# A change to a kernel

A Trainium2 kernel in raw Bass. Each change is traced through the code before it is run; then its result is given, and at the end why.

## The inputs

From the reference program:

~~~python
kernel_name = 'mk_metaformer_d1_conv_nhwc256_r2_9c6d52'
~~~

The reference program's inputs, by name, type and shape:

~~~text
x: float32 [1, 256, 64, 128]
L0_conv_protein_pair: float32 [1, 256, 256, 64]
L0_conv_compound_pair: float32 [1, 64, 64, 64]
L0_conv_z_mask: float32 [1, 256, 64, 1]
L0_conv_ln_w: float32 [128]
L0_conv_ln_b: float32 [128]
L0_conv_lnc_w: float32 [64]
L0_conv_lnc_b: float32 [64]
L0_conv_gate_w: float32 [128, 64]
L0_conv_gate_b: float32 [64]
L0_conv_lin_w: float32 [128, 64]
L0_conv_lin_b: float32 [64]
L0_conv_eg_w: float32 [128, 128]
L0_conv_eg_b: float32 [128]
L0_conv_as_w: float32 [64, 128]
L0_conv_as_b: float32 [128]
L0_ffn_Wr: float32 [128, 8]
L0_ffn_br: float32 [8]
L0_ffn_ln_g: float32 [8, 128]
L0_ffn_ln_b: float32 [8, 128]
L0_ffn_W1: float32 [8, 128, 512]
L0_ffn_b1: float32 [8, 512]
L0_ffn_W2: float32 [8, 512, 128]
L0_ffn_b2: float32 [8, 128]
~~~

## The kernel

This version passes the check below. Parts that the changes do not touch are left out, as marked.

~~~python
import numpy as np
import concourse.bass as bass
from concourse import mybir
from contextlib import ExitStack
f32 = mybir.dt.float32
bf16 = mybir.dt.bfloat16
ALU = mybir.AluOpType
ACT = mybir.ActivationFunctionType
AX = mybir.AxisListType
P = 128
NP, NC, E, C = 256, 64, 128, 64
IC = NP // P
TG = 4
GROUPS = IC * NC // TG
GH = GROUPS // IC
# ... lines 16 to 18 left out
NE, D, H = 8, 128, 512
HC = H // P
NL = NE - 1
NG = 2 * NL
N = NP * NC
RB = 2
TR = RB * P
CAP = N + TR
# ... lines 27 to 29 left out
ROWS = NL * CAP + TR
SCALE = 16.0
ROW = D + 8
# ... lines 33 to 43 stand in the diff
u32 = mybir.dt.uint32
def pipeline(eng, count, unroll, stages, depth=2, before=None, after=None):
    longest = max(max(lag) if isinstance(lag, tuple) else lag for lag, _ in stages)
    peel = -(-(longest + depth) // unroll)
    def step(n, u, top):
        for lag, stage in stages:
            if isinstance(lag, tuple):
                at_work = [not isinstance(n, int) or 0 <= n - l < top for l in lag]
                if any(at_work):
                    stage(n, u, at_work)
                continue
            if isinstance(n, int) and not 0 <= n - lag < top:
                continue
            stage(n - lag, (u - lag) % unroll)
    for n in range(peel * unroll):
        if before and n % unroll == 0:
            before(n)
        step(n, n % unroll, count)
    if after:
        assert after[0] >= count - 1
    with eng.Fori(peel, count // unroll) as t:
        if before:
            before(t * unroll)
        for u in range(unroll):
            step(t * unroll + u, u, count)
    if after and after[0] == count - 1:
        after[1]()
    for n in range(count, count + longest):
        if before and n % unroll == 0:
            before(n)
        step(n, n % unroll, count)
        if after and after[0] == n:
            after[1]()
def wait_reuse(eng, sem, n, depth, base=0):
    if isinstance(n, int) and n < depth:
        if base:
            eng.wait_ge(sem, base)
        return
    eng.wait_ge(sem, n + (base - depth + 1))
def two_lists(eng, stages, before=None):
# ... lines 84 to 103 left out
def build(nc, x, pp, cp, z_mask, ln_w, ln_b, lnc_w, lnc_b, gate_w, gate_b, lin_w, lin_b, eg_w, eg_b,
          as_w, as_b, Wr, br, ffn_g, ffn_b, W1, b1, W2, b2, out, g_dram, row_dram, row2_dram):
    with ExitStack() as ctx:
        def sb(name, shape, dt=f32):
            return ctx.enter_context(nc.sbuf_tensor(name, shape, dt))
# ... lines 109 to 112 left out
        AB = ABz[:, NC:NC + IC * C * NC].rearrange("p (h c j) -> p h c j", h=IC, c=C)
        ABT = sb("ABT", [P, C // 2, P])
        CPz = sb("CPz", [P, C, NC])
        B = sb("B", [P, NC, C])
        CPraw = B
# ... lines 118 to 140 stand in the diff
        xnm, xvv, xrs, xsh = (work[:, a:a + 64].rearrange("p (s t) -> p s t", s=4) for a in (5296, 5360, 5424, 5488))
        Mk = sb("Mk", [P, IC * NC])
        Wz = sb("Wz", [P, 2 * C + E])
        colv = sb("colv", [P, 8])
        asz = sb("asz", [P, 2, E])
        asr = AB[:, 0, 0:2, :].rearrange("p c j -> p (c j)")
        Wr_ident = sb("Wr_ident", [P, NE + P])
        Wrs = Wr_ident[:, 0:NE]
        ident = Wr_ident[:, NE:]
# ... lines 150 to 159 left out
        xk = ABTf[:, 0:2048].rearrange("p (s t e) -> p s t e", s=4, t=TG)
        L = work[:, 3072:3584].rearrange("p (j e) -> p j e", e=NE)
        M1, M2, S1, S2, DL, LT, PA, PB, PT, PID = range(10)
        idx = sb("idx", [P, NC], u32)
        tot = sb("tot", [P, NG], bf16)
        run = sb("run", [P, NG])
        IG = sb("IG", [P, NG])
# ... lines 167 to 171 left out
        tau = sb("tau", [P, 1])
        taui = work[:, 5608:5609].bitcast(i32)
        nti = work[:, 0:2 * NG].bitcast(i32).rearrange("p (v g) -> p v g", v=2)
# ... lines 175 to 186 stand in the diff
                self.oh = take(oh, NE * nj).rearrange("p (j e) -> p j e", e=NE)
                self.rank = take(rank, NG * nj).rearrange("p (g j) -> p g j", g=NG)
                self.ohp = take(ohp, NG * nj // 2).bitcast(bf16).rearrange("p (g j) -> p g j", g=NG)
# ... lines 190 to 195 stand in the diff
        W1s = flat[:, 8192:12288].rearrange("p (e h) -> p e h", e=NE)
        W2s = flat[:, 12288:16384].rearrange("p (e k d) -> p e k d", e=NE, k=HC)
        b1r = CPz[0:1, :, :].rearrange("p c j -> p (c j)")
        ABf = AB[:, :, :, :].rearrange("p h c j -> p (h c j)")
        b2s = ABf[0:1, 0:NE * D]
        b2p = ABf[0:1, 1024:2560].bitcast(bf16).rearrange("p (r n) -> p r n", r=3)
# ... lines 202 to 213 stand in the diff
        gbT = ABf[:, 3200:3216]
        Am = ABf[:, 3328:4352].rearrange("p (e m) -> p e m", e=NE)
        Hf = ABf[:, 0:2 * RB * H].rearrange("p (e q h) -> p e q h", e=2, q=2)
# ... lines 217 to 221 left out
        mean16 = ABf[0:1, 4352:4480]
        ps = [ctx.enter_context(nc.psum_tensor(f"ps{i}", [P, 512], f32)) for i in range(8)]
        S = {n: sem(n) for n in (
# ... lines 225 to 233 stand in the diff
        s = type("S", (), S)
        x_loaded = [sem(f"x_loaded{u}") for u in range(XS)]
        g_stored = [sem(f"g_stored{u}") for u in range(4)]
        g_loaded = [sem(f"g_loaded{u}") for u in range(4)]
        pp_loaded = [sem(f"pp_loaded{u}") for u in range(IC)]
        moved = [sem(f"moved{u}") for u in range(4)]
        scattered = sem("scattered")
        fw_loaded = sem("fw_loaded")
# ... lines 242 to 251 left out
        def _(sp):
# ... lines 253 to 257 left out
            def load_x(n, u):
# ... lines 259 to 265 left out
                if u % 4 == 0:
                    for q in range(2):
                        sp.dma_start(CPraw[q * C:(q + 1) * C, bass.ds(n * 2, 8), :],
                                     cpv[:, bass.ds(n * 2, 8), :]).then_inc(s.cp_loaded, 16)
            for n in range(GROUPS):
                load_x(n, n % XS)
            for h in range(IC):
                if h == 0:
                    for v in range(4):
                        sp.wait_ge(g_stored[v], 16 * (GROUPS // 4))
                else:
# ... lines 277 to 298 stand in the diff
                sp.dma_start(rows_of[NL * CAP:ROWS, :].rearrange("(p b) r -> p b r", b=RB), pad[:, :, 0:width]).then_inc(s.pads_out, 16)
            sp.wait_ge(s.cnt_done, 1)
            for v, (rows_of, width) in enumerate(lists):
                _, counts = nc.values_load_multi_w_load_instructions(nti[0:1, 1, v * NL:(v + 1) * NL], [mybir.EngineType.SP],
                                                                     min_val=0, max_val=N)
                for g in range(NL):
                    sp.dma_start(rows_of[bass.ds(counts[g] + g * CAP, TR), :].rearrange("(p b) r -> p b r", b=RB),
                                 pad[:, :, 0:width]).then_inc(s.pads_out, 16)
            sp.wait_ge(s.f_step, FSTEPS)
            for r in range(3):
                sp.dma_start(b2K[r:r + 1, :], b2p[:, r, :]).then_inc(s.b3f_dma, 16)
# ... lines 310 to 314 left out
            def load_tile(n, u, c, p):
# ... lines 316 to 321 left out
                rows_of, width = lists[p]
# ... lines 323 to 325 left out
        def _(pool):
# ... lines 327 to 337 left out
            pool.affine_select(out=ident[:, :], in_=ident[:, :], compare_op=ALU.not_equal, fill=1.0,
                               base=0, pattern=[[-1, P]], channel_multiplier=1).then_inc(s.p_setup, 1)
# ... lines 340 to 342 left out
            pool.affine_select(out=tri[:, :], in_=tri[:, :], compare_op=ALU.is_ge, fill=0.0,
                               base=-1, pattern=[[1, P]], channel_multiplier=-1).then_inc(s.p_setup, 1)
# ... lines 345 to 360 left out
            rs_x(0, 0)
            for n in range(GROUPS):
                if n % XB == 1 and n // XB + 1 < GROUPS // XB:
# ... lines 364 to 375 stand in the diff
                    if n >= 4:
                        pool.wait_ge(moved[n % 4], 16 * TG * (n // 4))
                    for j in range(TG * n, TG * (n + 1)):
                        pool.indirect_dma_start(row_dram, bass.IndirectOffsetOnAxis(ap=idx[:, j:j + 1], axis=0),
                                                rows[:, j, :], None).then_inc(moved[n % 4], 16)
                def set_keep(b):
                    pool.memset(choices[b].keep, 1.0).then_inc(s.keep_set, 1)
                    pool.wait_ge(s.keep_set, 2 * b + 1)
                    pool.memset(choices[b].keep[:, :, 0:1], 0.0).then_inc(s.keep_set, 1)
                def scatter(j0, j1):
                    for j in range(j0, j1):
# ... lines 387 to 394 stand in the diff
                        move_rows(g)
                    pool.wait_ge(s.blk_done, 2 * PAIRS)
                    set_keep(1)
                    set_keep(2)
# ... lines 399 to 413 stand in the diff
            last_row = pool.to_reg(ROWS - 1)
            def store_tile(n, u, c, p):
                pool.wait_ge(s.y_done, n + 1)
                pool.sem_inc(s.store_next, 1)
                for b in range(RB):
# ... lines 419 to 421 left out
                    else:
                        pool.indirect_dma_start(out_rows, bass.IndirectOffsetOnAxis(ap=Rw[:, u, b, TOK:TOK + 1].bitcast(u32), axis=0),
                                                Rw[:, u, b, 0:D], None, bounds_check=last_token, oob_is_err=False).then_inc(o_stored[u], 16)
# ... lines 425 to 428 left out
        def _(act):
            col = lambda a: a.rearrange("(p o) -> p o", o=1)
# ... lines 431 to 450 left out
            def norm_x(n, u):
# ... lines 452 to 455 left out
                for t in (2, 3):
                    c = u % XB * TG + t
                    i = act.activation(zh[:, u % 2, t, :], xr[:, u, t, :], ACT.Identity, bias=xsh[:, v, c:c + 1],
                                       scale=xrs[:, v, c:c + 1])
# ... lines 460 to 485 left out
            for h in range(IC):
                for m in range(C // 2 // 4):
                    act.wait_ge(s.abT_psum, h * 8 + m + 1)
# ... lines 489 to 495 stand in the diff
                                   ps[2 + m % 4][:, :].rearrange("p (c j) -> p c j", c=8), ACT.Copy).then_inc(s.blk_copied, 1)
                for q in range(PAIRS):
                    if q >= 4 or h:
                        act.wait_ge(s.blk_done, PAIRS * h + q - 3 if q >= 4 else PAIRS * h)
                    act.activation(ppc[:, q % 4, :, :, :], PPb[:, :, :].rearrange("p i (k c) -> p c k i", c=C)[:, 2 * q:2 * q + 2, :, :],
# ... lines 501 to 543 stand in the diff
                        a = act.activation(W2h[:, e, 0, :, :], W2s[:, e, :, :], ACT.Copy, scale=SCALE)
                    a.then_inc(s.w2_high, 1)
                    act.activation(mean16, meanw[0:1, :], ACT.Copy, scale=SCALE)
                    act.wait_ge(s.ft_setup, 1)
                    act.activation(gbT, ps[7][:, 0:2 * NE], ACT.Copy).then_inc(s.gb_kept, 1)
                    act.wait_ge(s.gb_kept, 1)
# ... lines 550 to 556 stand in the diff
            def xT_high(n, u, c, p):
                act.wait_ge(s.xT_psum, n + 1)
                act.activation(xTp[:, u % 5, 0, :], ps[u % 2][:, 0:TR], ACT.Copy).then_inc(s.xT_hi, 1)
# ... lines 560 to 572 left out
        def _(dve):
# ... lines 574 to 576 left out
            def stat_x(b):
                st, m = xstats, xmv
# ... lines 579 to 658 left out
            for q in range(2):
                lo, hi = q * C, (q + 1) * C
                dve.tensor_copy(CPz[lo:hi, q::2, :], CPraw[lo:hi, :, q::2].rearrange("k j c -> k c j")).then_inc(s.cp_done, 1)
            def choose(b):
                h, j0, j1 = BATCHES[b]
                nj, c = j1 - j0, choices[b]
                tails = [TAIL * b]
                def tail(i):
                    i.then_inc(s.tail, 1)
                    tails[0] += 1
                    dve.wait_ge(s.tail, tails[0])
# ... lines 670 to 680 stand in the diff
                    tail(dve.tensor_tensor(c.eqs, L[:, j0:j1, :], bc(c.m12[:, M1 + r, :]), ALU.is_equal))
                    tail(dve.tensor_tensor(c.eqs, c.eqs, k8, ALU.mult))
                    tail(dve.tensor_reduce(c.m12[:, S1 + r, :], c.eqs, AX.X, ALU.max))
# ... lines 684 to 695 left out
                for v, group in ((0, PT), (1, PID)):
                    i = dve.tensor_tensor(c.ohp[:, v * NL:(v + 1) * NL, :], c.m12[:, group, :].rearrange("p (o j) -> p o j", o=1).broadcast_to(lj),
                                          over(IG[:, v * NL:(v + 1) * NL], lj), ALU.is_equal)
# ... lines 699 to 714 stand in the diff
                if b == len(BATCHES) - 1:
                    dve.tensor_copy(nti[:, 1, :], run[:, :]).then_inc(s.cnt_done, 1)
# ... lines 717 to 720 left out
                if h:
                    for u in range(4):
                        dve.wait_ge(moved[u], 16 * NC // 4)
# ... lines 724 to 726 left out
                dve.wait_ge(s.w_given, b + 1)
                dve.tensor_scalar(rows[:, j0:j1, WLO:WHI + 1], rows[:, j0:j1, WLO:WHI + 1], 1.0 / SCALE, None, ALU.mult).then_inc(s.tail_done, 1)
# ... lines 729 to 801 stand in the diff
                i.then_inc(s.table, 1)
                steps[0] += 1
                dve.wait_ge(s.table, steps[0])
# ... lines 805 to 878 left out
        def _(pe):
# ... lines 880 to 898 left out
            def proj(n, u):
                pe.wait_ge(s.zT_copied, n + 1)
                wait_reuse(pe, s.ab_done, n, 2)
                for t in range(TG):
                    o = ps[2 + 2 * (u % 2) + t // 2][:, (t % 2) * 256:(t % 2) * 256 + 256]
                    i = pe.matmul(o, zT[:, u % 2, t, :], Wz[:, :], start=True, stop=True)
                i.then_inc(s.proj_done, 1)
# ... lines 906 to 912 stand in the diff
                for m in range(C // 2 // 4):
                    if h:
# ... lines 915 to 917 left out
                    if m < 2 and h:
                        pe.wait_ge(s.bT_copied, GH * h)
                    for a in range(4):
# ... lines 921 to 928 stand in the diff
                def beside_zeros(k, c, d):
                    at = NC + (k * C + c) * NC
# ... lines 931 to 933 left out
                for m in range(8):
                    if m >= 4:
                        pe.wait_ge(s.blk_copied, 8 * h + m - 3)
                    elif h:
                        pe.wait_ge(s.as_mul, GH * h)
                        pe.wait_ge(s.x1T_copied, GH * h)
                    for a in range(0, 8, 2):
# ... lines 941 to 943 left out
                        pe.wait_ge(s.pp_copied, PAIRS * h + c // 2 + 1)
                        for d in range(2):
# ... lines 946 to 997 stand in the diff
            def xT(n, u, c, p):
                if p:
# ... lines 1000 to 1062 left out
~~~

## The check

Each version is built for the chip and then run in the instruction-level simulator with its race detector on. The run must end, and the outputs must be finite and agree with the reference within bounds. A version can fail by a data race, a semaphore race, a deadlock, NaN or inf, wrong values, a read of memory that it has not written, or a refusal by the build. The simulator fills memory that was never written with NaN and refuses most reads of bytes that still belong to an earlier tile. The race detector takes semaphore waits and drains, with what follows from them, as order. Queue order serves between TensorE's matmuls and transposes, except in the row-tile case below; on another engine it does not order a compute instruction's write after an earlier compute instruction's read, whatever the distance. It also counts as data races, when nothing orders them, two engines on one PSUM bank and 32-partition quadrant, reads included; two matmuls from different row tiles of one tiling mode into one bank and quadrant; and two Pool instructions in which different Q7 cores both read or both write the same 16 partitions, the cores being counted from each operand's start partition. A wait on an engine's compute instruction covers its earlier compute instructions. Most reads of SBUF or PSUM bytes last written under another tensor's name are refused, padding included.

## Change 1, to the kernel above

~~~diff
--- before.py
+++ after.py
@@ -33,11 +33,11 @@
 R1, RS, SH, WLO, WHI, TOK, POS = range(D, D + 7)
 XN = ROW
 ROW2 = ROW + D
-X1LAG = 4
-STEPS = GH + X1LAG
-SPLIT = 28
+HEAD = 4
+SPLIT = 32
 BATCHES = ((0, 0, NC), (1, 0, SPLIT), (1, SPLIT, NC))
-AHEAD = 7
+AHEAD = 10
+MAGIC = float(0x5F3759DF)
 BIG = 3.0e38
 f16 = mybir.dt.float16
 i32 = mybir.dt.int32
@@ -118,23 +118,17 @@
         rows = sb("rows", [P, NC, ROW])
         xr = rows[:, :, :].rearrange("p j r -> p (j r)")[:, 0:XS * TG * E].rearrange("p (s t e) -> p s t e", s=XS, t=TG)
         work = sb("work", [P, 5632])
+        bh = work[:, 0:512].rearrange("p (s e) -> p s e", s=2)
+        bT = work[:, 1024:1536].rearrange("p (s e) -> p s e", s=2)
+        bst = work[:, 512:896].rearrange("p (j v) -> p j v", v=6)
+        x1st = work[:, 1536:1920].rearrange("p (j v) -> p j v", v=6)
         zh = work[:, 0:1024].rearrange("p (s t e) -> p s t e", s=2, t=TG)
         zT = work[:, 1024:2048].rearrange("p (s t e) -> p s t e", s=2, t=TG)
         ppc = work[:, 0:2048].rearrange("p (s d k i) -> p s d k i", s=4, d=2, k=IC)
         x1T = work[:, 2048:3072].rearrange("p (s t e) -> p s t e", s=2, t=TG)
         sg = work[:, 2048:5120].rearrange("p (s t w) -> p s t w", s=4, t=TG)
         gr = work[:, 3584:5632].rearrange("p (s t e) -> p s t e", s=4, t=TG)
-        stats_ = sb("stats", [P, 96])
-        mv_ = sb("mv", [P, 80])
-        vv_ = sb("vv", [P, 24])
-        rs_ = sb("rs", [P, 24])
-        shift_ = sb("shift", [P, 8])
-        stats2 = stats_[:, :].rearrange("p (s t v) -> p s t v", s=2, t=2 * TG)
-        mv2 = mv_[:, :].rearrange("p (s v t) -> p s v t", s=2, v=5)
-        vv2, rs2 = (a[:, :].rearrange("p (s t) -> p s t", s=2) for a in (vv_, rs_))
-        shift2 = shift_[:, :].rearrange("p (s t) -> p s t", s=2)
-        rsm_ = sb("rsm", [P, 8])
-        rsm2 = rsm_[:, :].rearrange("p (s t) -> p s t", s=2)
+        bsc = sb("bsc", [P, 2, NC])
         half = sb("half", [P, XB * TG])
         xstats = work[:, 5120:5216].rearrange("p (t v) -> p t v", t=XB * TG)
         xmv = work[:, 5216:5296].rearrange("p (v t) -> p v t", v=5)
@@ -175,12 +169,13 @@
         ntf = work[:, 64:64 + 8 * NG].rearrange("p (v g) -> p v g", v=8)
         Q = work[:, 320:328]
         gbM = sb("gbM", [2 * NE, 2 * NE])
-        TAIL, FSTEPS = 25, 16
+        STATS = 16
+        TAIL, FSTEPS = STATS + 23, 16
         EL = 4
         first_row = work[0:1, 512:512 + 2 * TP].bitcast(i32)
         experts = work[0:1, 768:768 + EL + 2 * TP + RING].bitcast(i32)
         class Choice:
-            def __init__(self, space, nj, eqs, oh, rank, ohp, keep, m12, base):
+            def __init__(self, space, nj, eqs, oh, rank, ohp, keep, m12, base, stat):
                 def take(start, size):
                     return space[:, start:start + size]
                 self.eqs = take(eqs, NE * nj).rearrange("p (j e) -> p j e", e=NE)
@@ -190,6 +185,7 @@
                 self.keep = take(keep, NG * nj // 2).bitcast(bf16).rearrange("p (g j) -> p g j", g=NG)
                 self.m12 = take(m12, 10 * nj).rearrange("p (v j) -> p v j", v=10)
                 self.base = take(base, NG)
+                self.stat = take(stat, 11 * nj)
         flat = PPb[:, :, :].rearrange("p a b -> p (a b)")
         W1h = flat[:, 0:4096].bitcast(f16).rearrange("p (e r h) -> p e r h", e=NE, r=2)
         W2h = flat[:, 4096:8192].bitcast(f16).rearrange("p (e r k d) -> p e r k d", e=NE, r=2, k=HC)
@@ -202,12 +198,15 @@
         b2K = ABf[:, 2560:3072].bitcast(bf16)
         nk = NG * SPLIT // 2
         at = 4480 + 2 * NE * SPLIT
-        choices = [Choice(work, NC, 2048, 2560, 2048, 2944, 4224, 3584, 4672),
-                   Choice(ABf, SPLIT, 4480, 4480 + NE * SPLIT, at, at + 2 * nk, at + 3 * nk, at + 4 * nk, at + 4 * nk + 10 * SPLIT),
-                   Choice(work, NC - SPLIT, 0, 512, 1024, 2816, 3712, 4608, 5376)]
-        at += 4 * nk + 10 * SPLIT + NG
+        choices = [Choice(work, NC, 2048, 2560, 2048, 2944, 4224, 3584, 4672, 4704),
+                   Choice(ABf, SPLIT, 4480, 4480 + NE * SPLIT, at, at + 2 * nk, at + 3 * nk, at + 4 * nk, at + 4 * nk + 10 * SPLIT,
+                          at + 4 * nk + 10 * SPLIT + NG),
+                   Choice(work, NC - SPLIT, 0, 512, 1024, 2816, 3712, 4608, 5376, 3584)]
+        at += 4 * nk + 21 * SPLIT + NG
         choices[2].keep = ABf[:, at:at + NG * (NC - SPLIT) // 2].bitcast(bf16).rearrange("p (g j) -> p g j", g=NG)
         at += NG * (NC - SPLIT) // 2
+        choices[2].stat = ABf[:, at:at + 11 * (NC - SPLIT)]
+        at += 11 * (NC - SPLIT)
         pad = ABf[:, at:at + RB * ROW2].rearrange("p (b r) -> p b r", b=RB)
         assert at + RB * ROW2 <= IC * C * NC
         gbn = ABf[0:2 * NE, 3072:3200]
@@ -225,9 +224,9 @@
             "w_loaded u_loaded v_setup p_setup t_setup cp_loaded cp_done "
             "x_normP x_normA norm_step x_shift x_prod x_stat x_aggr x_var x_rs zT_psum zT_copied proj_done sig_done ab_done "
             "abT_psum abT_copied pp_copied blk_done blk_copied "
-            "stat_done aggr w_var var_done rs_done b_step b_ready b_norm bT_psum bT_copied as_done as_mul x1_done "
-            "x1T_psum x1T_copied x1_kept logit_psum logit_done "
-            "rs_kept tail w_given rank_psum keep_set tail_done "
+            "b_step b_ready b_norm bT_psum bT_copied as_done as_mul x1_done x1_stat "
+            "x1T_psum x1T_copied logit_psum logit_done "
+            "tail w_given rank_psum keep_set tail_done "
             "table Q_done tbl_psum cnt_done tbl_done pads_out pad_set "
             "gbM_step f_step ft_setup gb_kept am_done w1_high w2_high b3f_dma "
             "store_next xn_done xT_psum xT_hi xT_lo y_psum y_done".split())}
@@ -277,22 +276,22 @@
                     sp.wait_ge(s.tail_done, 1)
                 sp.wait_ge(s.blk_done, PAIRS * (h + 1))
                 def load_gates(n, u):
-                    wait_reuse(sp, s.x1_kept, n, 4, GH * h)
-                    wait_reuse(sp, s.x1T_psum, n, 4, GH * h)
+                    wait_reuse(sp, s.x1_done, n, 4, GH * h)
                     sp.dma_start(gr[:, u, :, :].rearrange("p t e -> p (t e)"),
                                  g4[:, bass.ds(n + GH * h, 1), :].rearrange("p a q -> p (a q)")).then_inc(g_loaded[u], 16)
                     sp.dma_start(xk[:, u, :, :].rearrange("p t e -> p (t e)"),
                                  xg[h:h + 1, :, bass.ds(n, 1), :].rearrange("h p n q -> p (h n q)")).then_inc(g_loaded[u], 16)
-                def next_half(n, u):
+                for n in range(GH):
+                    load_gates(n, n % 4)
                     if h == 0:
                         pp_piece(1, n)
-                pipeline(sp, GH, 4, [(0, load_gates), (0, next_half)], depth=4)
-            sp.dma_start(W1s, W1.rearrange("e d h -> d e h")).then_inc(fw_loaded, 16)
-            sp.dma_start(W2s, W2.rearrange("e (k p) d -> p e k d", p=P)).then_inc(fw_loaded, 16)
-            sp.dma_start(b1r, b1.rearrange("(o e) d -> o (e d)", o=1)).then_inc(fw_loaded, 16)
-            sp.dma_start(gbn[0:NE, :], ffn_g).then_inc(fw_loaded, 16)
-            sp.dma_start(gbn[NE:, :], ffn_b).then_inc(fw_loaded, 16)
-            sp.dma_start(b2s, b2.rearrange("(o e) d -> o (e d)", o=1)).then_inc(fw_loaded, 16)
+                    if h == 1 and n == GH // 2:
+                        sp.dma_start(W1s, W1.rearrange("e d h -> d e h")).then_inc(fw_loaded, 16)
+                        sp.dma_start(W2s, W2.rearrange("e (k p) d -> p e k d", p=P)).then_inc(fw_loaded, 16)
+                        sp.dma_start(b1r, b1.rearrange("(o e) d -> o (e d)", o=1)).then_inc(fw_loaded, 16)
+                        sp.dma_start(gbn[0:NE, :], ffn_g).then_inc(fw_loaded, 16)
+                        sp.dma_start(gbn[NE:, :], ffn_b).then_inc(fw_loaded, 16)
+                        sp.dma_start(b2s, b2.rearrange("(o e) d -> o (e d)", o=1)).then_inc(fw_loaded, 16)
             sp.wait_ge(s.pad_set, 2)
             lists = ((row_dram, ROW), (row2_dram, ROW2))
             for rows_of, width in lists:
@@ -364,12 +363,6 @@
                     rs_x(n // XB + 1, n // XB + 1)
                 norm_x(n, n % XS)
             for h in range(IC):
-                def power(i, u, at_work):
-                    lo, hi = 0 if at_work[0] else TG, 3 * TG if at_work[1] else TG
-                    pool.wait_ge(s.var_done, i + (1 + STEPS * h))
-                    if not isinstance(i, int) or i < GH + 2:
-                        wait_reuse(pool, s.b_norm, i, 2, GH * h)
-                    pool.tensor_tensor(rs2[:, u % 2, lo:hi], vv2[:, u % 2, lo:hi], half[:, 0:hi - lo], ALU.pow).then_inc(s.rs_done, 1)
                 def move_rows(n):
                     if n == 0:
                         pool.wait_ge(s.tail_done, 1)
@@ -387,8 +380,7 @@
                         pool.indirect_dma_start(row_dram, bass.IndirectOffsetOnAxis(ap=idx[:, j:j + 1], axis=0),
                                                 rows[:, j, :], None).then_inc(scattered, 16)
                 if h == 0:
-                    pipeline(pool, GH, 2, [((0, X1LAG), power)])
-                    pool.wait_ge(s.tail, 12)
+                    pool.wait_ge(s.tail, 1)
                     set_keep(0)
                 else:
                     for g in range(AHEAD):
@@ -399,15 +391,10 @@
                     pool.memset(pad[:, :, :], 0.0).then_inc(s.pad_set, 1)
                     pool.wait_ge(s.pad_set, 1)
                     pool.memset(pad[:, :, TOK:POS + 1].bitcast(i32), 1 << 20).then_inc(s.pad_set, 1)
-                    for i in range(STEPS):
-                        power(i, i % 2, [i < GH, i >= X1LAG])
-                        if i % 2 == 0 and AHEAD + i // 2 < GH:
-                            move_rows(AHEAD + i // 2)
-                        if i == GH:
-                            pool.wait_ge(s.tail_done, 2)
-                        if i >= GH:
-                            scatter(TG * (i - GH), TG * (i - GH + 1))
-                    scatter(TG * X1LAG, SPLIT)
+                    for g in range(AHEAD, GH):
+                        move_rows(g)
+                    pool.wait_ge(s.tail_done, 2)
+                    scatter(0, SPLIT)
                     pool.wait_ge(s.tail_done, 3)
                     scatter(SPLIT, NC)
             last_token = pool.to_reg(N - 1)
@@ -489,7 +476,16 @@
                     act.activation(ABT[:, 4 * m:4 * m + 4, :].rearrange("p a i -> p (a i)"), ps[m % 2][:, :], ACT.Copy).then_inc(s.abT_copied, 1)
                 if h == 0:
                     act.wait_ge(s.cp_done, 2)
+                def weights(b):
+                    _, j0, j1 = BATCHES[b]
+                    act.wait_ge(s.tail, TAIL * b + STATS + 15)
+                    for col, scale in ((WLO, 1.0), (WHI, -1.0)):
+                        a = act.activation(rows[:, j0:j1, col:col + 1].rearrange("p j o -> p (j o)"), choices[b].m12[:, DL, :],
+                                           ACT.Sigmoid, scale=scale)
+                    a.then_inc(s.w_given, 1)
                 act.wait_ge(pp_loaded[h], 16 * 16)
+                if h:
+                    act.wait_ge(s.tail, 1)
                 def blk_copy(m):
                     act.wait_ge(s.blk_done, PAIRS * h + 4 * m + 4)
                     act.activation(B[:, :, 8 * m:8 * m + 8].rearrange("p j c -> p c j"),
@@ -501,43 +497,40 @@
                                    ACT.Copy).then_inc(s.pp_copied, 1)
                     if q >= 6 and q % 4 == 2:
                         blk_copy(q // 4 - 1)
+                        if h and q == 10:
+                            weights(0)
                 blk_copy(PAIRS // 4 - 1)
-                def await_norm(n, u):
-                    act.wait_ge(s.b_ready, n + (1 + GH * h))
-                    wait_reuse(act, s.bT_psum, n, 2, GH * h)
-                def bT_copy(n, u):
-                    act.wait_ge(s.bT_psum, n + (1 + GH * h))
-                    wait_reuse(act, s.as_done, n, 2, GH * h)
-                    act.activation(zT[:, u % 2, 0:2, :].rearrange("p t e -> p (t e)"), ps[u % 2][:, 0:256], ACT.Copy).then_inc(s.bT_copied, 1)
-                def norm_b(n, u):
-                    w = u % 2
+                g0 = GH * h
+                def norm_b(n):
+                    act.wait_ge(s.b_ready, 2 * h + (1 if n < HEAD else 2))
+                    wait_reuse(act, s.bT_psum, n, 2, g0)
                     for t in range(TG):
-                        i = act.activation(zh[:, w, 0:2, :].rearrange("p a e -> p (a e)")[:, t * C:(t + 1) * C],
-                                           B[:, bass.ds(n * TG + t, 1), :].rearrange("p a c -> p (a c)"), ACT.Identity,
-                                           bias=shift2[:, w, t:t + 1], scale=rsm2[:, w, t:t + 1])
+                        j = n * TG + t
+                        i = act.activation(bh[:, n % 2, t * C:(t + 1) * C], B[:, j, :], ACT.Identity, bias=bsc[:, 1, j:j + 1], scale=bsc[:, 0, j:j + 1])
                     i.then_inc(s.b_norm, 1)
-                def await_logit(n, u):
-                    act.wait_ge(s.logit_psum, n + (1 + GH * h))
-                def x1T_copy(n, u):
-                    act.wait_ge(s.x1T_psum, n + (1 + GH * h))
-                    wait_reuse(act, s.logit_psum, n, 2, GH * h)
-                    if h:
-                        act.wait_ge(moved[u], (n // 4) * (16 * TG) + 16 * TG)
-                    act.activation(x1T[:, u % 2, :, :].rearrange("p t e -> p (t e)"), ps[4 + u % 2][:, :], ACT.Copy).then_inc(s.x1T_copied, 1)
-                    act.activation(rows[:, bass.ds(n * TG, TG), 0:D], gr[:, u, :, :], ACT.Copy).then_inc(s.x1_kept, 1)
-                def logit_copy(n, u):
-                    act.activation(L[:, bass.ds(n * TG, TG), :], ps[6][:, :].rearrange("p (t e) -> p t e", t=TG)[:, :, 0:NE],
+                def bT_copy(n):
+                    act.wait_ge(s.bT_psum, n + (1 + g0))
+                    wait_reuse(act, s.as_done, n, 2, g0)
+                    act.activation(bT[:, n % 2, :], ps[n % 2][:, 0:256], ACT.Copy).then_inc(s.bT_copied, 1)
+                def x1T_copy(n):
+                    act.wait_ge(s.x1T_psum, n + (1 + g0))
+                    wait_reuse(act, s.logit_psum, n, 2, g0)
+                    act.activation(x1T[:, n % 2, :, :].rearrange("p t e -> p (t e)"), ps[4 + n % 2][:, :], ACT.Copy).then_inc(s.x1T_copied, 1)
+                def logit_copy(n):
+                    act.wait_ge(s.logit_psum, n + (1 + g0))
+                    act.activation(L[:, n * TG:(n + 1) * TG, :], ps[6][:, :].rearrange("p (t e) -> p t e", t=TG)[:, :, 0:NE],
                                    ACT.Copy).then_inc(s.logit_done, 1)
-                def weights(b):
-                    _, j0, j1 = BATCHES[b]
-                    act.wait_ge(s.tail, TAIL * b + 15)
-                    for col, scale in ((WLO, 1.0), (WHI, -1.0)):
-                        a = act.activation(rows[:, j0:j1, col:col + 1].rearrange("p j o -> p (j o)"), choices[b].m12[:, DL, :],
-                                           ACT.Sigmoid, scale=scale)
-                    a.then_inc(s.w_given, 1)
-                pipeline(act, GH, 4, [(0, await_norm), (1, bT_copy), (0, norm_b),
-                                      (6, await_logit), (4, x1T_copy), (6, logit_copy)],
-                         after=(GH - 1, lambda: weights(1)) if h else None)
+                for t in range(GH + 4):
+                    if t < GH:
+                        norm_b(t)
+                    if 0 <= t - 1 < GH:
+                        bT_copy(t - 1)
+                    if 0 <= t - 3 < GH:
+                        x1T_copy(t - 3)
+                    if 0 <= t - 4:
+                        logit_copy(t - 4)
+                    if h and t == SPLIT // TG + 5:
+                        weights(1)
                 if h:
                     act.wait_ge(fw_loaded, 16 * 6)
                     for e in range(NE):
@@ -550,7 +543,7 @@
                     for e in range(NE):
                         a = act.activation(Am[:, e, :], ident[:, :], ACT.Identity, bias=gbT[:, NE + e:NE + e + 1], scale=gbT[:, e:e + 1])
                     a.then_inc(s.am_done, 1)
-                weights(2 * h)
+                    weights(2)
             for e in range(NE):
                 act.wait_ge(s.ft_setup, e + 2)
                 act.activation(W1h[:, e, 0, :], ps[e % 4][:, :], ACT.Copy).then_inc(s.w1_high, 1)
@@ -670,11 +663,32 @@
                 over = lambda a, shape: a.rearrange("p (t o) -> p t o", o=1).broadcast_to(shape)
                 k8 = K8[:, :].rearrange("p (o e) -> p o e", o=1).broadcast_to([P, nj, NE])
                 bc = lambda a: over(a, [P, nj, NE])
+                dve.wait_ge(s.x1_stat, GH * h + j1 // TG)
+                sc = c.stat[:, 0:3 * nj].rearrange("p (v j) -> p v j", v=3)
+                v, y, hv, sq = (c.stat[:, a * nj:(a + 2) * nj].rearrange("p (v j) -> p v j", v=2) for a in (3, 5, 7, 9))
+                st = x1st[:, j0:j1, :]
+                dve.tensor_tensor(sc[:, 0, :], st[:, :, 1], st[:, :, 4], ALU.add)
+                dve.tensor_tensor(sc[:, 1, :], st[:, :, 1], st[:, :, 4], ALU.subtract)
+                tail(dve.tensor_tensor(sc[:, 2, :], st[:, :, 2], st[:, :, 5], ALU.add))
+                dve.tensor_scalar(sc[:, 0, :], sc[:, 0, :], -0.5, None, ALU.mult)
+                tail(dve.tensor_tensor(sc[:, 1, :], sc[:, 1, :], sc[:, 1, :], ALU.mult))
+                tail(dve.scalar_tensor_tensor(sc[:, 2, :], sc[:, 1, :], D / 4.0, sc[:, 2, :], ALU.mult, ALU.add))
+                dve.tensor_scalar(v[:, 0, :], sc[:, 2, :], 1.0 / D, 1e-5, ALU.mult, ALU.add)
+                tail(dve.tensor_scalar(v[:, 1, :], sc[:, 2, :], (1.0 + 1e-5) / D, 1e-10, ALU.mult, ALU.add))
+                dve.tensor_scalar(hv, v, -0.5, None, ALU.mult)
+                tail(dve.tensor_scalar(y.bitcast(i32), v.bitcast(i32), 1, None, ALU.arith_shift_right))
+                tail(dve.tensor_scalar(y.bitcast(i32), y.bitcast(i32), -1.0, MAGIC, ALU.mult, ALU.add))
+                for _ in range(3):
+                    tail(dve.tensor_tensor(sq, y, y, ALU.mult))
+                    tail(dve.tensor_tensor(sq, sq, hv, ALU.mult))
+                    tail(dve.scalar_tensor_tensor(y, sq, 1.5, y, ALU.add, ALU.mult))
+                sh, dv = (rows[:, j0:j1, q:q + 1].rearrange("p j o -> p (j o)") for q in (SH, RS))
+                dve.tensor_scalar(dv, y[:, 1, :], 1.0, None, ALU.mult)
+                tail(dve.tensor_tensor(sc[:, 0, :], sc[:, 0, :], y[:, 1, :], ALU.mult))
+                assert tails[0] == TAIL * b + STATS
+                dve.tensor_scalar(sh, sc[:, 0, :], 1.0, None, ALU.add)
                 dve.wait_ge(s.logit_done, GH * h + j1 // TG)
-                dve.wait_ge(s.x1T_copied, GH * h + j1 // TG)
-                dve.wait_ge(s.x1_kept, GH * h + j1 // TG)
-                dve.wait_ge(s.rs_kept, GH * h + j1 // TG)
-                tail(dve.tensor_tensor(L[:, j0:j1, :], L[:, j0:j1, :], bc(rows[:, j0:j1, R1:R1 + 1].rearrange("p j o -> p (j o)")), ALU.mult))
+                tail(dve.tensor_tensor(L[:, j0:j1, :], L[:, j0:j1, :], bc(y[:, 0, :]), ALU.mult))
                 tail(dve.tensor_tensor(L[:, j0:j1, :], L[:, j0:j1, :], brb[:, :].rearrange("p (o e) -> p o e", o=1).broadcast_to([P, nj, NE]), ALU.add))
                 for r in range(2):
                     tail(dve.tensor_reduce(c.m12[:, M1 + r, :], L[:, j0:j1, :], AX.X, ALU.max))
@@ -699,16 +713,14 @@
                 tail(i)
                 dve.wait_ge(s.keep_set, 2 * b + 2)
                 fl = lambda a: a.rearrange("p g j -> p (g j)")
+                dve.tensor_scalar(c.base, IG[:, :], float(CAP), -1.0, ALU.mult, ALU.add)
                 tail(dve.tensor_tensor_scan(fl(c.rank), fl(c.keep), fl(c.ohp), 0.0, ALU.mult, ALU.add))
+                dve.tensor_tensor(c.base, c.base, run[:, :], ALU.add)
                 tail(dve.tensor_copy(tot[:, :], c.rank[:, :, nj - 1:nj].rearrange("p g o -> p (g o)")))
-                dve.tensor_scalar(c.base, IG[:, :], float(CAP), -1.0, ALU.mult, ALU.add)
-                sh, dv = (rows[:, j0:j1, q:q + 1].rearrange("p j o -> p (j o)") for q in (SH, RS))
-                tail(dve.tensor_tensor(sh, sh, dv, ALU.mult))
-                dve.tensor_tensor(c.base, c.base, run[:, :], ALU.add)
-                tail(dve.tensor_scalar(sh, sh, -1.0, 1.0, ALU.mult, ALU.add))
                 dve.wait_ge(s.rank_psum, b + 1)
                 if h == 0:
                     dve.memset(rows[:, :, POS + 1:], 0.0)
+                    dve.memset(rows[:, :, R1:R1 + 1], 0.0)
                 dve.tensor_copy(rows[:, j0:j1, TOK:TOK + 1].rearrange("p j o -> p (j o)").bitcast(i32), tokid[:, h, j0:j1])
                 dve.tensor_tensor(run[:, :], run[:, :], ps[7][:, 64:64 + NG], ALU.add)
                 tail(dve.tensor_tensor(c.base, c.base, ps[7][:, 0:NG], ALU.add))
@@ -729,73 +741,64 @@
             for h in range(IC):
                 dve.wait_ge(s.blk_copied, 8 * h + 8)
                 g0 = GH * h
-                def statistics(i, u, at_work):
-                    w = u % 2
-                    lo, hi = 0 if at_work[0] else TG, 2 * TG if at_work[1] else TG
-                    if at_work[0]:
-                        for t in range(TG):
-                            b = dve.bn_stats(stats2[:, w, t, :], B[:, bass.ds(i * TG + t, 1), :].rearrange("p a c -> p (a c)"))
-                    if at_work[1]:
-                        dve.wait_ge(s.x1_done, i + (1 + g0 - X1LAG))
-                        for t in range(TG):
-                            b = dve.bn_stats(stats2[:, w, TG + t, :], gr[:, (u - X1LAG) % 4, t, :])
-                    b.then_inc(s.stat_done, 1)
-                    if not isinstance(i, int) or 2 <= i < GH + 2:
-                        dve.wait_ge(s.b_ready, i + (g0 - 1))
-                    if not isinstance(i, int) or i >= X1LAG + 2:
-                        dve.wait_ge(s.rs_kept, i + (g0 - X1LAG - 1))
-                    dve.wait_ge(s.stat_done, i + (1 + STEPS * h))
-                    st, m = stats2[:, w, lo:hi, :], mv2[:, w, :, lo:hi]
-                    dve.tensor_tensor(m[:, 1, :], st[:, :, 1], st[:, :, 4], ALU.add)
-                    dve.tensor_tensor(m[:, 2, :], st[:, :, 1], st[:, :, 4], ALU.subtract)
-                    dve.tensor_tensor(m[:, 4, :], st[:, :, 2], st[:, :, 5], ALU.add).then_inc(s.aggr, 1)
-                    dve.wait_ge(s.aggr, i * 2 + (1 + 2 * STEPS * h))
-                    dve.tensor_scalar(m[:, 0, :], m[:, 1, :], 0.5, None, ALU.mult)
-                    dve.tensor_tensor(m[:, 3, :], m[:, 2, :], m[:, 2, :], ALU.mult).then_inc(s.aggr, 1)
-                    dve.wait_ge(s.aggr, i * 2 + (2 + 2 * STEPS * h))
-                    m = mv2[:, w, :, :]
-                    for at, part, width in ((at_work[0], slice(0, TG), C), (at_work[1], slice(TG, 2 * TG), D)):
-                        if at:
-                            a = dve.scalar_tensor_tensor(m[:, 1, part], m[:, 3, part], width / 4.0, m[:, 4, part], ALU.mult, ALU.add)
-                    a.then_inc(s.w_var, 1)
-                    dve.wait_ge(s.w_var, i + (1 + STEPS * h))
-                    if at_work[0]:
-                        a = dve.tensor_scalar(vv2[:, w, 0:TG], m[:, 1, 0:TG], 1.0 / C, 1e-5, ALU.mult, ALU.add)
-                    if at_work[1]:
-                        dve.tensor_scalar(vv2[:, w, TG:2 * TG], m[:, 1, TG:], 1.0 / D, 1e-5, ALU.mult, ALU.add)
-                        a = dve.tensor_scalar(vv2[:, w, 2 * TG:], m[:, 1, TG:], (1.0 + 1e-5) / D, 1e-10, ALU.mult, ALU.add)
-                    a.then_inc(s.var_done, 1)
-                def deviations(i, u, at_work):
-                    w = (u - 1) % 2
-                    dve.wait_ge(s.rs_done, i + STEPS * h)
-                    if at_work[1] and h:
-                        dve.wait_ge(moved[(u - X1LAG - 1) % 4], (i - X1LAG - 1) // 4 * (16 * TG) + 16 * TG)
-                    if at_work[1]:
-                        at = bass.ds((i - X1LAG - 1) * TG, TG)
-                        dve.tensor_scalar(rows[:, at, R1:RS + 1].rearrange("p t v -> p v t"),
-                                          rs2[:, w, TG:].rearrange("p (v t) -> p v t", v=2), 1.0, None, ALU.mult)
-                        dve.tensor_scalar(rows[:, at, SH:SH + 1].rearrange("p t o -> p (t o)"), mv2[:, w, 0, TG:], 1.0, None,
-                                          ALU.mult).then_inc(s.rs_kept, 1)
-                    if at_work[0]:
-                        if not isinstance(i, int) or i >= 3:
-                            dve.wait_ge(s.b_norm, i + (g0 - 2))
-                        elif h:
-                            dve.wait_ge(s.b_norm, g0)
-                        mask = Mk[:, bass.ds((i - 1) * TG + GH * TG * h, TG)]
-                        dve.tensor_tensor(rsm2[:, w, :], rs2[:, w, 0:TG], mask, ALU.mult).then_inc(s.b_step, 1)
-                        dve.wait_ge(s.b_step, (i - 1) * 2 + (1 + 2 * GH * h))
-                        dve.scalar_tensor_tensor(shift2[:, w, :], mv2[:, w, 0, 0:TG], -1.0, rsm2[:, w, :], ALU.mult, ALU.mult).then_inc(s.b_step, 1)
-                        dve.wait_ge(s.b_step, (i - 1) * 2 + (2 + 2 * GH * h))
-                        dve.tensor_tensor(shift2[:, w, :], shift2[:, w, :], mask, ALU.add).then_inc(s.b_ready, 1)
-                def gate_b(n, u4):
+                steps = [0]
+                def bstep(i):
+                    i.then_inc(s.b_step, 1)
+                    steps[0] += 1
+                    dve.wait_ge(s.b_step, steps[0] + h * 2 * 18)
+                def stat_b(j0, j1):
+                    for j in range(j0, j1):
+                        i = dve.bn_stats(bst[:, j, :], B[:, j, :])
+                    return i
+                def scale_b(j0, j1, i):
+                    nj = j1 - j0
+                    st = bst[:, j0:j1, :]
+                    m1, m2, m4, y = (work[:, a:a + nj] for a in (896, 960, 1920, 1984))
+                    hv, sq = (work[:, a:a + nj] for a in (512, 560))
+                    mask = Mk[:, GH * TG * h + j0:GH * TG * h + j1]
+                    bstep(i)
+                    dve.tensor_tensor(m1, st[:, :, 1], st[:, :, 4], ALU.add)
+                    dve.tensor_tensor(m2, st[:, :, 1], st[:, :, 4], ALU.subtract)
+                    bstep(dve.tensor_tensor(m4, st[:, :, 2], st[:, :, 5], ALU.add))
+                    dve.tensor_scalar(m1, m1, -0.5, None, ALU.mult)
+                    bstep(dve.tensor_tensor(m2, m2, m2, ALU.mult))
+                    bstep(dve.scalar_tensor_tensor(m4, m2, C / 4.0, m4, ALU.mult, ALU.add))
+                    bstep(dve.tensor_scalar(m4, m4, 1.0 / C, 1e-5, ALU.mult, ALU.add))
+                    dve.tensor_scalar(hv, m4, -0.5, None, ALU.mult)
+                    bstep(dve.tensor_scalar(y.bitcast(i32), m4.bitcast(i32), 1, None, ALU.arith_shift_right))
+                    bstep(dve.tensor_scalar(y.bitcast(i32), y.bitcast(i32), -1.0, MAGIC, ALU.mult, ALU.add))
+                    for _ in range(3):
+                        bstep(dve.tensor_tensor(sq, y, y, ALU.mult))
+                        bstep(dve.tensor_tensor(sq, sq, hv, ALU.mult))
+                        bstep(dve.scalar_tensor_tensor(y, sq, 1.5, y, ALU.add, ALU.mult))
+                    bstep(dve.tensor_tensor(bsc[:, 0, j0:j1], y, mask, ALU.mult))
+                    bstep(dve.tensor_tensor(m1, m1, bsc[:, 0, j0:j1], ALU.mult))
+                    dve.tensor_tensor(bsc[:, 1, j0:j1], m1, mask, ALU.add).then_inc(s.b_ready, 1)
+                def gate_b(n):
                     dve.wait_ge(s.as_done, n + (1 + g0))
-                    dve.wait_ge(g_loaded[u4], (n // 4) * 32 + (32 + 32 * 4 * h))
-                    v = ps[2 + u4 % 2][:, :].rearrange("p (t e) -> p t e", t=TG)
-                    dve.tensor_tensor(gr[:, u4, :, :], v, gr[:, u4, :, :], ALU.mult).then_inc(s.as_mul, 1)
+                    dve.wait_ge(g_loaded[n % 4], (n // 4) * 32 + (32 + 32 * 4 * h))
+                    v = ps[2 + n % 2][:, :].rearrange("p (t e) -> p t e", t=TG)
+                    dve.tensor_tensor(gr[:, n % 4, :, :], v, gr[:, n % 4, :, :], ALU.mult).then_inc(s.as_mul, 1)
+                    if h:
+                        dve.wait_ge(moved[n % 4], (n // 4) * (16 * TG) + 16 * TG)
                     dve.wait_ge(s.as_mul, n + (1 + g0))
-                    dve.tensor_tensor(gr[:, u4, :, :], gr[:, u4, :, :], xk[:, u4, :, :], ALU.add).then_inc(s.x1_done, 1)
-                pipeline(dve, GH, 4, [(X1LAG, gate_b), ((0, X1LAG), statistics), ((1, X1LAG + 1), deviations)],
-                         after=(GH, lambda: choose(1)) if h else None)
+                    dve.tensor_tensor(rows[:, n * TG:(n + 1) * TG, 0:D], gr[:, n % 4, :, :], xk[:, n % 4, :, :], ALU.add).then_inc(s.x1_done, 1)
+                    dve.wait_ge(s.x1_done, n + (1 + g0))
+                    for t in range(TG):
+                        i = dve.bn_stats(x1st[:, n * TG + t, :], rows[:, n * TG + t, 0:D])
+                    i.then_inc(s.x1_stat, 1)
+                if h:
+                    dve.wait_ge(s.b_norm, GH)
+                scale_b(0, HEAD * TG, stat_b(0, HEAD * TG))
+                stat_b(16, 32)
+                gate_b(0)
+                stat_b(32, 48)
+                gate_b(1)
+                scale_b(HEAD * TG, NC, stat_b(48, NC))
+                for n in range(2, GH):
+                    gate_b(n)
+                    if h and n == SPLIT // TG + 2:
+                        choose(1)
                 choose(2 * h)
             steps = [0]
             def step(i):
@@ -906,7 +909,7 @@
             pipeline(pe, GROUPS, 4, [(0, zT_x), (1, proj)])
             pe.wait_ge(s.ab_done, GROUPS)
             def ranks(b):
-                pe.wait_ge(s.tail, TAIL * b + 18)
+                pe.wait_ge(s.tail, TAIL * b + STATS + 18)
                 pe.matmul(ps[7][:, 0:NG], tri[:, :], tot[:, :], start=True, stop=True)
                 pe.matmul(ps[7][:, 64:64 + NG], allone[:, :], tot[:, :], start=True, stop=True).then_inc(s.rank_psum, 1)
             for h in range(IC):
@@ -921,8 +924,6 @@
                         c = 2 * (4 * m + a)
                         i = pe.transpose(ps[m % 2][:, a * P:(a + 1) * P], AB[:, h, c:c + 2, :].rearrange("p c j -> p (c j)"), ident[:, :])
                     i.then_inc(s.abT_psum, 1)
-                if h:
-                    ranks(0)
                 pe.wait_ge(s.abT_copied, h * 8 + 8)
                 pe.wait_ge(s.cp_done, 2)
                 whole = NC + IC * C * NC + NC
@@ -946,52 +947,66 @@
                             for k in range(IC):
                                 i = pe.matmul(o, ppc[:, c // 2 % 4, d, k, :], beside_zeros(k, c + d, d), start=False, stop=(d == 1 and k == IC - 1))
                         i.then_inc(s.blk_done, 1)
+                    if h and m == 1:
+                        ranks(0)
                 pe.wait_ge(s.blk_copied, 8 * h + 8)
                 g0 = GH * h
-                def bT(n, u):
+                def b_trans(n):
                     pe.wait_ge(s.b_norm, n + (1 + g0))
                     wait_reuse(pe, s.bT_copied, n, 2, g0)
                     for a in range(2):
-                        i = pe.transpose(ps[u % 2][:, a * P:(a + 1) * P], zh[:, u % 2, a, :], ident[:, :])
+                        i = pe.transpose(ps[n % 2][:, a * P:(a + 1) * P], bh[:, n % 2, a * P:(a + 1) * P], ident[:, :])
                     i.then_inc(s.bT_psum, 1)
-                def as_mm(n, u):
+                def as_mm(n):
                     pe.wait_ge(s.bT_copied, n + (1 + g0))
-                    if not (isinstance(n, int) and n < 2):
+                    if n >= 2:
                         pe.wait_ge(s.as_mul, n + (g0 - 1))
                     for a in range(2):
-                        o = ps[2 + u % 2][:, a * 256:(a + 1) * 256]
-                        i = pe.matmul(o, zT[:, u % 2, a, :], asz[:, :, :].rearrange("p a e -> p (a e)"), start=True, stop=True)
+                        o = ps[2 + n % 2][:, a * 256:(a + 1) * 256]
+                        i = pe.matmul(o, bT[:, n % 2, a * P:(a + 1) * P], asz[:, :, :].rearrange("p a e -> p (a e)"), start=True, stop=True)
                     i.then_inc(s.as_done, 1)
-                def x1T_mm(n, u):
+                def x1T_mm(n):
                     pe.wait_ge(s.x1_done, n + (1 + g0))
                     wait_reuse(pe, s.x1T_copied, n, 2, g0)
                     for t in range(TG):
-                        i = pe.transpose(ps[4 + u % 2][:, t * P:(t + 1) * P], gr[:, u, t, :], ident[:, :])
+                        i = pe.transpose(ps[4 + n % 2][:, t * P:(t + 1) * P], rows[:, n * TG + t, 0:D], ident[:, :])
                     i.then_inc(s.x1T_psum, 1)
-                def logit(n, u):
+                def logit(n):
                     pe.wait_ge(s.x1T_copied, n + (1 + g0))
                     wait_reuse(pe, s.logit_done, n, 1, g0)
                     for t in range(TG):
-                        i = pe.matmul(ps[6][:, t * P:(t + 1) * P], x1T[:, u % 2, t, :], Wr_ident[:, 0:P], start=True, stop=True)
+                        i = pe.matmul(ps[6][:, t * P:(t + 1) * P], x1T[:, n % 2, t, :], Wr_ident[:, 0:P], start=True, stop=True)
                     i.then_inc(s.logit_psum, 1)
-                pipeline(pe, GH, 4, [(0, bT), (1, as_mm), (3, x1T_mm), (5, logit)],
-                         after=(GH - 1, lambda: ranks(1)) if h else None)
+                for t in range(GH + 4):
+                    if t < GH:
+                        b_trans(t)
+                    if 0 <= t - 1 < GH:
+                        as_mm(t - 1)
+                    if 0 <= t - 3 < GH:
+                        x1T_mm(t - 3)
+                    if 0 <= t - 4:
+                        logit(t - 4)
+                    if h and t == SPLIT // TG + 5:
+                        ranks(1)
                 if h:
                     pe.wait_ge(fw_loaded, 16 * 6)
                     pe.matmul(ps[7][:, 0:2 * NE], gbn, gbM[:, :], start=True, stop=True).then_inc(s.ft_setup, 1)
                     pe.wait_ge(s.gb_kept, 1)
                 if h:
                     ranks(2)
+            def fold(e):
+                pe.matmul(ps[e % 4][:, :], Am[:, e, :], W1s[:, e, :], start=True, stop=False)
+                pe.matmul(ps[e % 4][:, :], mean16, b1r[:, e * H:(e + 1) * H], start=False, stop=True).then_inc(s.ft_setup, 1)
+            pe.wait_ge(s.am_done, 1)
+            for e in range(4):
+                fold(e)
             pe.wait_ge(s.Q_done, 1)
             for k in range(4):
                 i = pe.matmul(ps[6][0:1, k * P:(k + 1) * P], Q[:, k:k + 1], ident[:, :], start=True, stop=True)
             i.then_inc(s.tbl_psum, 1)
-            pe.wait_ge(s.am_done, 1)
-            for e in range(NE):
-                if e >= 4:
-                    pe.wait_ge(s.f_step, 2 + e - 4)
-                pe.matmul(ps[e % 4][:, :], Am[:, e, :], W1s[:, e, :], start=True, stop=False)
-                pe.matmul(ps[e % 4][:, :], mean16, b1r[:, e * H:(e + 1) * H], start=False, stop=True).then_inc(s.ft_setup, 1)
+            for e in range(4, NE):
+                pe.wait_ge(s.f_step, 2 + e - 4)
+                fold(e)
             pe.wait_ge(s.f_step, FSTEPS)
             pe.wait_ge(s.b3f_dma, 48)
             pe.wait_ge(s.tbl_done, 1)
~~~

### Trace

1. The diff, in order.
 - Constants: SPLIT 28 to 32, AHEAD 7 to 10, HEAD = 4, MAGIC; X1LAG and STEPS go.
 - Buffers: bh, bT, bst and x1st are cut from `work`; `bsc` is new; six small statistics tensors go. TAIL = STATS + 23 = 39. Each Choice gets `stat` (11*nj columns) and ABf offsets move.
 - Semaphores: x1_stat is new; stat_done, aggr, w_var, var_done, rs_done, x1_kept and rs_kept go.
 - SP: unrolled gate loads wait on x1_done; fw loads move to h=1, n=8.
 - Pool: `power` goes; set_keep(0) waits tail 1; move_rows(10..15) follow set_keep.
 - ACT: batched norm_b; weights(0) moves to h=1, q=10, weights(1) to t=13; new tail 1 wait.
 - DVE: rsqrt by shift and Newton in choose and scale_b; gate_b writes `rows`.
 - PE: ranks(0) after m=1, ranks(1) at t=13, x1 transposed from `rows`, folds 0..3 before Q_done.

2. Do the counts agree? The choose preamble tails: sc2, square, combine, v, shift, magic make 6; three Newton rounds of 3 make 15; the mean product makes 16 = STATS, as asserted. The two `sh` tails removed later account for 25 - 2 = 23. `tot` stays eighteenth after the preamble, matching `STATS + 18`. scale_b: 1 for bn_stats, then m4, square, combine, m4, shift, magic (7), nine (16), bsc0 and m1 (18). Two calls give 36 = `h * 2 * 18`. Both hold.

3. Layout of `work`. bh 0:512, bst 512:896, m1 896, m2 960, bT 1024:1536, x1st 1536:1920, m4 1920, y 1984:2048. hv 512 and sq 560 with nj at most 48 end at 608, over bst rows 0..15. Are these rows still live? In the first call, m1, m2 and m4 read them and the bstep on m4 is waited before hv. In the second call rows start at 16, byte column 608. No live overlap. The final read of m1 by the unwaited bsc1 write is covered by the next bstep on bn_stats.

4. ABf: at = 4480 + 512 = 4992, nk = 224. Rank ends at+448, ohp at+672, keep at+896, m12 at+1216, base at+1230, stat at+1582. The increment is 896 + 672 + 14 = 1582, giving 6574; keep2 to 6798; stat2 to 7150; pad 528 to 7678, below 8192. choices[0].stat is 4704:5408, past base at 4686. SBUF needs 240 fewer columns and 128 more, so it shrinks.

5. Old contents of those ranges. ppc 0:2048 is read by PE; ACT's last blk_copy waits all blk_done, and DVE waits `blk_copied, 8 * h + 8`, so bst, x1st, bh and bT writes come later. In the other direction, at h=1 ACT writes ppc over x1st. `act.wait_ge(s.tail, 1)` sits on the third read of st, and a wait covers the earlier DVE instructions. PE's reads of bh and bT in h=0 precede its h=1 abT_psum, on which ACT waits. ACT's own reads of B are covered through PE's b_norm wait and that same abT_psum.

6. Pool writes keep(0), 4224:4672, after tail 1. That is gr slots 1 and 2. Only DVE reads gr now, since x1T_mm takes `rows`; tail 1 follows every gate_b. SP refills gr at h=1 only after tail_done 1, which follows w_given 1, so m12 and stat are finished. Within a half, `wait_reuse(sp, s.x1_done, n, 4, GH * h)` at n=4 waits for 1 (or 17), the add that read both gr and xk slot 0.

7. `rows`. gate_b at h=1 overwrites half 0's rows: `moved[n % 4]` at `(n // 4) * 64 + 64` precedes the add; n=10 waits moved[2] for 192. PE's earlier reads are covered by the as_done wait. RS and SH of rows 0..31 in choose(1) come after gates 0..10 have waited. ACT's weights wait a tail beyond them. R1 is no longer computed, but `dve.memset(rows[:, :, R1:R1 + 1], 0.0)` initializes it before tail_done 1 permits the row DMAs, so no NaN bytes are moved.

8. Could the start of a half block? DVE does scale_b(0..15), gate 0, gate 1, then scale_b(16..63). PE t=1 and t=2 give as_mm 0 and 1; they need norm_b 0..2, which need only b_ready 1. ACT t=3 needs x1T_psum(0), from x1_done 1. At t=4 norm_b waits b_ready 2, which DVE reaches after gate 1. bsc is rewritten at h=1 only after `b_norm, GH`.

9. Could choose(1) at n=10 block? It needs logit_done 24, i.e. logit 7 at PE t=11. There as_mm(10) needs as_mul through gate 8, and x1T_mm(8) needs gate 8. Reaching ranks(1) at t=13 needs as_mm(12), asking gate 10's multiply, and x1T_mm(10), asking gate 10. Both are issued before choose(1). ACT t=13 needs the same. Pool provides keep_set 4 after blk_done only, then move_rows 10..15, which never wait on the h=1 gates. The wait for moved = 256 is met. No cycle.

10. choose(0) crosses into h=1. PE ranks(0) after m=1 needs q 0..7 of pp_copied; ACT at q=6 needs blk_done for 4. At q=10 ACT waits blk_done for 8, produced before ranks(0), then tail 31, which needs no rank. PE waits tail 34, which needs keep_set 2 from Pool after tail 1. This closes too. ranks(0) uses ps[7], while the blocks use ps[2..5].

11. ps[7] reuse: gb matmul after choose(1)'s reads? PE x1T_mm(11) waits gate 11, issued after choose(1), so yes. gb_kept precedes ranks(2). ps[0..3] for folds: ps[0..1] were read by ACT before am_done; ps[2..3] by gates that x1_done covers. Am, mean16 and W1s are ready through am_done and fw_loaded. Folds 0..3 need no f_step, and tbl_psum still comes before fold 4. DVE's f_step lines are left out.

12. fw loads at n=8: W1s and W2s lie in PPb, b1r in CPz, b2s and gbn in ABf. SP already waited blk_done 2*PAIRS, so block reads are over. Choice 1 starts at 4480, beyond gbn 3072:3200.

13. Arithmetic. st1 + st4 times -0.5 is minus the mean; square of the difference times width/4 plus the M2 sums gives the variance sum. y(1.5 - v y²/2) is Newton. The shift is on int32 views; the Trainium skill states bit-vector mode passes raw bits. The magic subtraction runs in fp32, inexact above 2^24: an error near 64 counts of 2^23, below 1e-5 of the seed, gone after three rounds. SH becomes 1 - mean*rs as before; the B shift is mask - mean*scale as before. Immediate handling for the shift by the builder is not printed.

14. In-place and neighbouring DVE operations: within `choose` and `scale_b` every dependent pair has a tail or bstep between; base is written before scan's tail, then added, with tot's tail before the psum add. Sound.

15. Weighing: no printed place fails. The riskiest new access is ACT's ppc write over x1st in h=1, closed by `act.wait_ge(s.tail, 1)`; next is the position of ranks(1), closed in step 9. The forecast is a pass, with remaining doubt in left-out lines.

Verdict before the run: it passes the check (chance of passing: 83 in 100).

### Result

The version passed the check. It also gave the right result on a Trainium2 chip.

## Why change 1 passed

A near version read memory that it had not written, or went out of bounds:

~~~text
RuntimeError: Attempt to read data for sbuf tensor rows (id: 11) accessed memory that's partially uninitialized
~~~

From that version to this one:

~~~diff
--- before.py
+++ after.py
@@ -721,4 +721,5 @@
                 if h == 0:
                     dve.memset(rows[:, :, POS + 1:], 0.0)
+                    dve.memset(rows[:, :, R1:R1 + 1], 0.0)
                 dve.tensor_copy(rows[:, j0:j1, TOK:TOK + 1].rearrange("p j o -> p (j o)").bitcast(i32), tokid[:, h, j0:j1])
                 dve.tensor_tensor(run[:, :], run[:, :], ps[7][:, 64:64 + NG], ALU.add)
~~~

The weak place is column R1 of `rows`. Before the change `deviations` filled it with `dve.tensor_scalar(rows[:, at, R1:RS + 1]...`. That function is gone. The reciprocal deviation for the logits now comes from `bc(y[:, 0, :])`, and `choose` writes only the SH and RS columns from the statistics. Yet the Pool row moves still send whole rows, `rows[:, j, :]`, so all 136 columns are read, R1 among them.

What keeps this right is `dve.memset(rows[:, :, R1:R1 + 1], 0.0)` under `if h == 0`. It covers all 64 rows, and no later printed line writes R1. It stands before the increment of `tail_done`, and `move_rows(0)` waits for `tail_done` 1. The half 1 scatters therefore find R1 written as well.

The near version differs by that line alone. It stopped with "rows (id: 11) accessed memory that's partially uninitialized". The message names the tensor but not the instruction; the reader is likely an indirect DMA of `move_rows`.

The rule, that bytes never written may as a rule not be read, comes from the stated check and the message. By the printed code the values in R1 no longer feed the logits. What the near version would give on a chip was not run.

The trace in hindsight. The forecast was right. Step 7 decided it: it saw that R1 is "no longer computed" and named the memset that fills it before `tail_done` 1 lets the row DMAs go. No step that carries the forecast is false, but two are loosely worded. Step 3 says "byte column 608", yet 608 is a column of 4-byte elements. Step 9 says that Pool gives `keep_set` 4 "after blk_done only", yet `move_rows(0)` to `move_rows(9)` stand before it on Pool, with their waits for `tail_done` 1 and for `moved`; none of these waits on a half 1 gate, so no cycle follows. The tail counts (16, 39, 34), the ABf offsets up to 7678 and the `choose(1)` order at gate 10 recount as stated. Step 15 ranked the `ppc` write over `x1st` and the place of `ranks(1)` above R1; the near run shows that R1 was a real place to break. Step 13 left open how the builder treats the shift immediate, and step 11 noted that the DVE `f_step` lines are not printed; the pass settles both for the simulator, and the separate chip run gave the right result.

To carry over. When a change removes the code that computed one column of a buffer, check whether a DMA still moves the whole row, and find the line that writes that column before the first such DMA.
